# A change to a kernel

A Trainium2 kernel in raw Bass. Each change is traced through the code before it is run; then its result is given, and at the end why.

## The inputs

From the reference program:

~~~python
kernel_name = 'mk_gnn_preln_d2_gnn_r32_d6fd5d'
~~~

The reference program's inputs, by name, type and shape:

~~~text
x: float32 [256, 512]
src: int32 [4352]
dst: int32 [4352]
edge_attr_20: float32 [4352, 20]
edge_attr_4: float32 [4352, 4]
edge_weight: float32 [4352]
L0_gnn_weight: float32 [512, 512]
L0_gnn_bias: float32 [512]
L1_gnn_w_in2f_s: float32 [128, 32]
L1_gnn_w_in2f_v: float32 [128, 32]
L1_gnn_W1: float32 [20, 32]
L1_gnn_b1: float32 [32]
L1_gnn_W2: float32 [32, 192]
L1_gnn_b2: float32 [192]
L1_gnn_w_f2o1_s: float32 [64, 128]
L1_gnn_w_f2o1_v: float32 [64, 128]
L1_gnn_w_f2o2_s: float32 [128, 128]
L1_gnn_w_f2o2_v: float32 [128, 128]
~~~

## The kernel

This version passes the check below. Parts that the changes do not touch are left out, as marked.

~~~python
import concourse.bass as bass
from concourse import mybir
from contextlib import ExitStack
def gnn_preln_kernel(nc, x, idx, dst_row, f_t, yr, w0, bias0, w1, w2, b2, w_in, w_o1s, w_o1vt, w_o2s, w_o2v,
                     eye, iota, ident_iota, out):
    fp32 = mybir.dt.float32
    fp32r = mybir.dt.float32r
    bf16 = mybir.dt.bfloat16
    i32 = mybir.dt.int32
    ALU = mybir.AluOpType
    ACT = mybir.ActivationFunctionType
    P = 128
    N, D = x.shape
    NH = N // P
    KD = D // P
    T = dst_row.shape[1] // P
    E = T * P
    TG = 4
    NG = (T + TG - 1) // TG
    F = w1.shape[1] // TG
    B = w_in.shape[0]
    C = 4 * F
    S = 8
    KF = f_t.shape[0]
    RG = 3
    RW = 4
    RY = 6
    POOL_FILTERS = (0, 1, 3, 4)
    LATE = NG - 1
    WARM = 8
    WAVES = ((0, 2), (2, 6), (6, 12), (12, 20), (20, 28), (28, 32), (32, T))
    LN_EPS = 1e-5
    IS3 = 3.0 ** -0.5
    SB = B ** -0.5
    SF = (2 * F) ** -0.5
    def tiles(g):
        return min(TG, T - TG * g)
    ctx = ExitStack()
    with ctx:
        def sb(name, shape, dt=fp32):
            return ctx.enter_context(nc.sbuf_tensor(name, shape, dt))
        def sem(name):
            return ctx.enter_context(nc.semaphore(name))
# ... lines 44 to 46 left out
        f_sb = sb("f_sb", [KF, NG * P])
# ... lines 48 to 56 left out
        o1s_sb = sb("o1s_sb", [2 * F, B])
        o1vt_sb = sb("o1vt_sb", [B, P])
        o2s_sb = sb("o2s_sb", [B, B])
        o2v_sb = sb("o2v_sb", [B, B])
        id_iota = sb("id_iota", [P, P + NH])
        id_sb, iota_c = id_iota[:, 0:P], id_iota[:, P:P + NH]
        eye_sb = sb("eye_sb", [P, NH, N], bf16)
        idp = sb("idp", [P, 2 * T, 2], bf16)
        iota_r = sb("iota_r", [P, N], bf16)
        idb = sb("idb", [P, P], bf16)
        Os = sb("Os", [P, T, N], bf16)
        OdT = sb("OdT", [P, NH, E])
        Od = OdT[:, 0, :].bitcast(bf16).rearrange("p (t n) -> p t n", t=T)
        OsR = sb("OsR", [P, RG, TG, N], fp32r)
        st6 = sb("st6", [P, NH, 6])
        mv1 = sb("mv1", [P, NH, 2])
        h1 = sb("h1", [P, NH, D])
        h1T = sb("h1T", [P, NH, KD, P])
        xb = sb("xb", [P, NH, D])
        ve = sb("ve", [P, NH])
        neghalf = sb("neghalf", [P, 2 * NH])
        CI = sb("CI", [P, NH, N], bf16)
        A = sb("A", [P, NH, N], fp32r)
        deg = sb("deg", [P, 2 * NH])
        scales = sb("scales", [P, 2 * NH])
        dinv, s1 = scales[:, 0:NH], scales[:, NH:2 * NH]
        hW_hi = sb("hW_hi", [P, NH, D], fp32r)
# ... lines 84 to 86 left out
        sq = sb("sq", [P, NH])
        h2, h2T = h1, h1T
        ve2 = sb("ve2", [P, NH])
        s2 = sb("s2", [P, NH])
        H = sb("H", [P, NH, C])
        za = sb("za", [P, NG * P])
        hX = sb("hX", [P, NG * P], fp32r)
        hY = sb("hY", [P, NG * P], fp32r)
# ... lines 95 to 98 left out
        Wsb = w0_sb
        warmup = sb("warmup", [P, 512], bf16)
        WY = sb("WY", [P, RY, TG, S * F])
        late = dst_bc[:].bitcast(fp32)
        M = late[:, 0:RG * TG * S * F].rearrange("p (o b t n) -> p o b t n", o=RG, b=2, t=TG)
# ... lines 104 to 107 left out
        wc_sb = sb("wc_sb", [P, B])
# ... lines 109 to 112 left out
        bank = [ctx.enter_context(nc.psum_tensor(f"bank{i}", [P, 512], fp32)) for i in range(8)]
        bT = bank[2][:, :].bitcast(bf16)
        (d_x, d_idx, d_iota, d_dst, d_f, d_yr, d_w0, d_b0, d_w1, d_w2, d_b2, d_win, d_o1s, d_o1v, d_o2s, d_o2v, d_id,
         d_eye, d_out) = [sem("dma_" + n) for n in
                         "x idx iota dst f yr w0 b0 w1 w2 b2 win o1s o1v o2s o2v id eye out".split()]
        names = ("half warmup idp idb st mv1 ve h1 tp1 h1T hW "
                 "onehot adj CI CT A degve scales hW_hi hW_lo L0 xb x1 "
                 "h2 neg_h2 tp2 h2T sq ve2 s2 H Hs "
                 "z zabs zexp zln hT hhi hXlo hYlo w2hi w2lo ones b2r b2p W Wsb "
                 "y WYp WYd OdT OsR "
                 "G part prod MA MB MhA MhB MlA MlB MlA_late MlB_late scat "
                 "scatA aggA aggT wc wcs o1 os1 ta te tl rl os1T fin os2 ov o")
        q = {n: sem("s_" + n) for n in names.split()}
        def wave(t):
            return next(i for i, (t0, t1) in enumerate(WAVES) if t0 <= t < t1) + 1
        zb = (bank[2], bank[3], bank[7])
        gbank = (bank[0], bank[1], bank[7])
        fbank = [bank[i] for i in (3, 2, 0, 1, 3, 2, 3, 2, 3)]
        def weighted(g):
            own = [i for i in range(NG) if (i in POOL_FILTERS) == (g in POOL_FILTERS)]
            return q["WYp" if g in POOL_FILTERS else "WYd"], own.index(g) + 1
        def weight_filters(eng, wait_ge, g):
            t0, n = TG * g, tiles(g)
            w = Wsb[:, g % RW, 0:n * P].rearrange("p (t k f) -> p t k f", t=n, k=4)
            wy = WY[:, g % RY, 0:n, :].rearrange("p t (k f) -> p t k f", k=S)
            yv = y[:, t0:t0 + n, 1:4].unsqueeze(3).broadcast_to((P, n, 3, F))
            y0 = y[:, t0:t0 + n, 0:1].unsqueeze(3).broadcast_to((P, n, 2, F))
            wait_ge(q["Wsb"], g + 1)
            wait_ge(q["y"], 1)
            eng.tensor_tensor(wy[:, :, 0:8:4, :], w[:, :, 0:2, :], y0, ALU.mult)
            eng.tensor_tensor(wy[:, :, 1:4, :], w[:, :, 2:3, :].broadcast_to((P, n, 3, F)), yv, ALU.mult)
            eng.tensor_tensor(wy[:, :, 5:8, :], w[:, :, 3:4, :].broadcast_to((P, n, 3, F)), yv,
                              ALU.mult).then_inc(weighted(g)[0], 1)
        block = ctx.enter_context(nc.Block())
        @block.sync
        def _(sp):
            sp.dma_start(idx_sb[:], idx).then_inc(d_idx, 16)
            sp.dma_start(x_sb[:, :, :], x.rearrange("(a p) d -> p a d", p=P)).then_inc(d_x, 16)
            sp.dma_start(w0_sb[:, :, :], w0.rearrange("(k p) n -> p k n", p=P)).then_inc(d_w0, 16)
            sp.dma_start(b0_sb[:], bias0.broadcast_to((P, D))).then_inc(d_b0, 16)
            sp.dma_start(win_sb[:], w_in).then_inc(d_win, 16)
            sp.dma_start(o1s_sb[:], w_o1s).then_inc(d_o1s, 16)
            sp.dma_start(dst_bc[:], dst_row.broadcast_to((P, E))).then_inc(d_dst, 16)
            sp.dma_start(o1vt_sb[:], w_o1vt).then_inc(d_o1v, 16)
            sp.dma_start(o2s_sb[:], w_o2s).then_inc(d_o2s, 16)
            sp.dma_start(o2v_sb[:], w_o2v).then_inc(d_o2v, 16)
            for a in range(NH):
                sp.wait_ge(q["ov"], a + 1)
                sp.dma_start(out[a * P:(a + 1) * P, B:], o_sb[:, a, B:]).then_inc(d_out, 16)
            sp.wait_ge(d_out, 16 * (NH + 1))
        @block.scalar
        def _(act):
            act.dma_start(iota_r[:], iota).then_inc(d_iota, 16)
            act.dma_start(w1_sb[:], w1).then_inc(d_w1, 16)
            act.dma_start(f_sb[:], f_t).then_inc(d_f, 16)
            act.dma_start(id_iota[:], ident_iota).then_inc(d_id, 16)
            act.dma_start(w2_sb[:], w2).then_inc(d_w2, 16)
            act.dma_start(b2_sb[:], b2).then_inc(d_b2, 16)
            act.dma_start(yr_sb[:, :, :], yr).then_inc(d_yr, 16)
            act.dma_start(eye_sb[:, :, :], eye).then_inc(d_eye, 16)
            nc.scalar.preload_act_table_set("natural_log_exp_and_others")
            def absolute(c):
                lo, hi = 512 * c, min(512 * (c + 1), NG * P)
                act.wait_ge(q["z"], c + 1)
                nc.scalar.activation(za[:, lo:hi], zb[c][:, 0:hi - lo], ACT.Abs).then_inc(q["zabs"], 1)
            absolute(0)
            for a in range(NH):
                act.wait_ge(q["tp1"], a + 1)
                nc.scalar.activation(h1T[:, a, :, :], bank[(6, 1)[a]][:, :], ACT.Copy).then_inc(q["h1T"], 1)
            absolute(1)
            absolute(2)
            act.wait_ge(d_w2, 16)
            nc.scalar.activation(w2_hi[:], w2_sb[:], ACT.Copy).then_inc(q["w2hi"], 1)
            act.wait_ge(q["zabs"], 3)
            nc.scalar.activation(za[:], za[:], ACT.Exp, scale=-1.0).then_inc(q["zexp"], 1)
            act.wait_ge(q["zexp"], 1)
            act.wait_ge(q["half"], 1)
            nc.scalar.activation(za[:], za[:], ACT.Ln, bias=warm[:, 0:1], scale=0.5).then_inc(q["zln"], 1)
            act.wait_ge(q["hT"], 3)
            nc.scalar.activation(hX[0:64, :], za[0:64, :], ACT.Copy).then_inc(q["hhi"], 1)
            nc.scalar.activation(hY[64:128, :], za[64:128, :], ACT.Copy).then_inc(q["hhi"], 1)
            def scatter_onehots(g):
                t0, n = TG * g, tiles(g)
                act.wait_ge(q["onehot"], wave(t0 + n - 1))
                if g >= RG:
                    act.wait_ge(q["scat"], g - RG + 1)
                nc.scalar.activation(OsR[:, g % RG, 0:n, :], Os[:, t0:t0 + n, :], ACT.Copy).then_inc(q["OsR"], 1)
            scatter_onehots(0)
            scatter_onehots(1)
            def filters_out(g):
                act.wait_ge(q["W"], g + 1)
                if g == 0:
                    act.wait_ge(q["hW"], NH)
                if g >= RW:
                    act.wait_ge(*weighted(g - RW))
                n = tiles(g)
                nc.scalar.activation(Wsb[:, g % RW, 0:n * P], fbank[g][:, 0:n * P], ACT.Copy).then_inc(q["Wsb"], 1)
            act.wait_ge(q["scales"], 1)
            for a in range(NH):
                act.wait_ge(q["hW"], a + 1)
                nc.scalar.activation(hW_hi[:, a, :], bank[a][:, :], ACT.Copy, scale=s1[:, a:a + 1]).then_inc(q["hW_hi"], 1)
            act.wait_ge(q["x1"], 1)
            nc.scalar.activation(h2[:, 0, :], x1[:, 0, :], ACT.Identity, bias=xsum[:, 0:1],
                                 scale=-float(D)).then_inc(q["neg_h2"], 1)
            for a in range(NH):
                act.wait_ge(q[("neg_h2", "h2")[a]], 1)
                if a > 0:
                    act.wait_ge(q["sq"], a)
                nc.scalar.activation(za[:, 0:D], h2[:, a, :], ACT.Square, accum_out=sq[:, a:a + 1]).then_inc(q["sq"], 1)
            for g in range(4):
                filters_out(g)
            act.wait_ge(q["s2"], 1)
            for a in range(NH):
                act.wait_ge(q["H"], a + 1)
                nc.scalar.activation(H[:, a, :], bank[6 + a][:, 0:C], ACT.Copy, scale=s2[:, a:a + 1]).then_inc(q["Hs"], 1)
            filters_out(4)
            scatter_onehots(2)
            filters_out(5)
            for g in range(NG):
                n = tiles(g)
                o = g % RG
                act.wait_ge(q["MB"], g + 1)
                if g >= RG:
                    act.wait_ge(q["scat"], g - RG + 1)
                nc.scalar.activation(Mh[:, o, 1, 0:n, :], M[:, o, 1, 0:n, :], ACT.Copy).then_inc(q["MhB"], 1)
                act.wait_ge(q["MA"], g + 1)
                nc.scalar.activation(Mh[:, o, 0, 0:n, :], M[:, o, 0, 0:n, :], ACT.Copy).then_inc(q["MhA"], 1)
                if g == 1:
                    act.wait_ge(q["wc"], 1)
                    nc.scalar.activation(wc_sb[:], bank[6][:, 0:B], ACT.Copy, scale=SF * SB).then_inc(q["wcs"], 1)
                if RG <= g + 1 < NG:
                    scatter_onehots(g + 1)
                if g in (0, 1, 3):
                    filters_out({0: 6, 1: 7, 3: 8}[g])
            act.wait_ge(q["scat"], NG)
            nc.scalar.activation(aggT[:, 1, :], bank[5][:, 0:N], ACT.Copy).then_inc(q["aggT"], 1)
            act.wait_ge(q["os1"], 1)
            nc.scalar.activation(ta[:], bank[2][:, 0:N], ACT.Abs, scale=SF).then_inc(q["ta"], 1)
            act.wait_ge(q["ta"], 1)
            nc.scalar.activation(te[:], ta[:], ACT.Exp, scale=-1.0).then_inc(q["te"], 1)
            act.wait_ge(q["te"], 1)
            nc.scalar.activation(ta[:], te[:], ACT.Ln, bias=warm[:, 0:1], scale=0.5).then_inc(q["tl"], 1)
# ... lines 255 to 257 left out
        def _(pool):
            nc.gpsimd.memset(warm[:], 0.5).then_inc(q["half"], 1)
            nc.gpsimd.memset(neghalf[:], -0.5).then_inc(q["half"], 1)
            nc.gpsimd.memset(ones[:], 1.0).then_inc(q["ones"], 1)
            nc.gpsimd.memset(scratch[:], 4.0).then_inc(q["half"], 1)
            pool.wait_ge(q["half"], 3)
            nc.gpsimd.tensor_tensor(scratch[:], scratch[:], neghalf[:], ALU.pow).then_inc(q["half"], 1)
            pool.wait_ge(d_b2, 16)
            nc.gpsimd.tensor_copy(b2p[:], b2_sb[:]).then_inc(q["b2p"], 1)
            pool.wait_ge(q["b2p"], 1)
            nc.gpsimd.tensor_tensor(b2r[:], b2_sb[0:64, :], b2p[0:64, :], ALU.subtract).then_inc(q["b2r"], 1)
            pool.wait_ge(q["b2r"], 1)
            nc.gpsimd.tensor_copy(b2p[0:64, :], b2r[:]).then_inc(q["b2p"], 1)
            pool.wait_ge(q["b2p"], 2)
            nc.gpsimd.tensor_tensor(b2p[0:32, :], b2r[0:32, :], b2p[0:32, :], ALU.subtract).then_inc(q["b2p"], 1)
            pool.wait_ge(q["b2p"], 3)
            pool.wait_ge(q["degve"], 1)
            pool.wait_ge(q["half"], 2)
            nc.gpsimd.tensor_tensor(scales[:], deg[:], neghalf[:], ALU.pow).then_inc(q["scales"], 1)
            pool.wait_ge(d_b0, 16)
            pool.wait_ge(d_x, 16)
            nc.gpsimd.tensor_tensor(xb[:, :, :], x_sb[:, :, :], b0_sb[:].unsqueeze(1).broadcast_to((P, NH, D)),
                                    ALU.add).then_inc(q["xb"], 1)
            pool.wait_ge(d_yr, 16)
            nc.gpsimd.tensor_tensor(y[:, :, :], yr_sb[:, :, 0:4], yr_sb[:, :, 4:5].broadcast_to((P, T, 4)),
                                    ALU.mult).then_inc(q["y"], 1)
            weight_filters(nc.gpsimd, pool.wait_ge, 0)
            pool.wait_ge(q["sq"], NH)
            nc.gpsimd.tensor_scalar(ve2[:], sq[:], B / D, LN_EPS * D * D * B, ALU.mult, ALU.add).then_inc(q["ve2"], 1)
            pool.wait_ge(q["ve2"], 1)
            nc.gpsimd.tensor_tensor(s2[:], ve2[:], neghalf[:, 0:NH], ALU.pow).then_inc(q["s2"], 1)
            weight_filters(nc.gpsimd, pool.wait_ge, 1)
            weight_filters(nc.gpsimd, pool.wait_ge, 3)
            weight_filters(nc.gpsimd, pool.wait_ge, 4)
            for g in range(LATE):
                n = tiles(g)
                o = g % RG
                pool.wait_ge(q["MhB"], g + 1)
                if g >= RG:
                    pool.wait_ge(q["scat"], g - RG + 1)
                nc.gpsimd.tensor_tensor(Ml[:, o, 1, 0:n, :], M[:, o, 1, 0:n, :], Mh[:, o, 1, 0:n, :].bitcast(fp32),
                                        ALU.subtract).then_inc(q["MlB"], 1)
                if g < LATE - 1:
                    pool.wait_ge(q["MhA"], g + 1)
                    nc.gpsimd.tensor_tensor(Ml[:, o, 0, 0:n, :], M[:, o, 0, 0:n, :], Mh[:, o, 0, 0:n, :].bitcast(fp32),
                                            ALU.subtract).then_inc(q["MlA"], 1)
        @block.vector
        def _(dve):
            def onehots(w):
                t0, t1 = WAVES[w]
                n = t1 - t0
                nodes = iota_r[:].rearrange("p (h k) -> p h k", k=2).unsqueeze(1).broadcast_to((P, n, P, 2))
                for first, into in ((0, Os), (T, Od)):
                    of_edge = idp[:, first + t0:first + t1, :].unsqueeze(2).broadcast_to((P, n, P, 2))
                    last = nc.vector.tensor_tensor(into[:, t0:t1, :].rearrange("p t (h k) -> p t h k", k=2), nodes, of_edge,
                                                   ALU.is_equal)
                last.then_inc(q["onehot"], 1)
            nc.vector.memset(warmup[:], 0.0).then_inc(q["warmup"], 1)
            dve.wait_ge(d_idx, 16)
            nc.vector.tensor_copy(idp[:, :, :], idx_sb[:, :].unsqueeze(2).broadcast_to((P, 2 * T, 2))).then_inc(q["idp"], 1)
# ... lines 318 to 322 left out
            for a in range(NH):
                nc.vector.bn_stats(st6[:, a, :], x_sb[:, a, :]).then_inc(q["st"], 1)
                dve.wait_ge(q["st"], a + 1)
                nc.vector.bn_aggr(mv1[:, a, :], st6[:, a, :]).then_inc(q["mv1"], 1)
                dve.wait_ge(q["mv1"], a + 1)
                nc.vector.tensor_scalar(h1[:, a, :], x_sb[:, a, :], mv1[:, a, 0:1], 0.0, ALU.subtract,
                                        ALU.max).then_inc(q["h1"], 1)
            nc.vector.tensor_scalar(ve[:], mv1[:, :, 1], LN_EPS, None, ALU.add).then_inc(q["ve"], 1)
            onehots(2)
            onehots(3)
            dve.wait_ge(d_id, 16)
            nc.vector.tensor_copy(idb[:], id_sb).then_inc(q["idb"], 1)
            dve.wait_ge(q["w2hi"], 1)
            nc.vector.tensor_tensor(w2_lo[:], w2_sb[:], w2_hi[:].bitcast(fp32), ALU.subtract).then_inc(q["w2lo"], 1)
            dve.wait_ge(d_o1s, 16)
            nc.vector.tensor_scalar(o1s_sb[F:2 * F, :], o1s_sb[F:2 * F, :], IS3, None, ALU.mult).then_inc(q["o1"], 1)
            dve.wait_ge(q["zln"], 1)
            for c in range(3):
                lo, hi = 512 * c, min(512 * (c + 1), NG * P)
                nc.vector.scalar_tensor_tensor(za[:, lo:hi], zb[c][:, 0:hi - lo], 0.0, za[:, lo:hi],
                                               ALU.max, ALU.add).then_inc(q["hT"], 1)
            onehots(4)
            onehots(5)
            onehots(6)
            dve.wait_ge(q["adj"], 1)
            dve.wait_ge(d_eye, 16)
            for a in range(NH):
                nc.vector.scalar_tensor_tensor(CI[:, a, :], bank[4 + a][:, 0:N], 1.0, eye_sb[:, a, :], ALU.min,
                                               ALU.add).then_inc(q["CI"], 1)
            dve.wait_ge(q["CT"], 1)
            for a in range(NH):
# ... lines 354 to 359 left out
            def node_onehots(a, c):
                lo, hi = c * E // 2, (c + 1) * E // 2
                nc.vector.tensor_scalar(OdT[:, a, lo:hi], dst_bc[:, lo:hi], iota_c[:, a:a + 1], None,
                                        ALU.is_equal).then_inc(q["OdT"], 1)
            dve.wait_ge(q["hhi"], 2)
            nc.vector.tensor_tensor(hX[64:128, :], za[0:64, :], hX[0:64, :].bitcast(fp32), ALU.subtract).then_inc(q["hXlo"], 1)
            for a in range(NH):
                dve.wait_ge(q["hW_hi"], a + 1)
                nc.vector.scalar_tensor_tensor(hW_lo[:, a, :], bank[a][:, :], s1[:, a:a + 1],
                                               hW_hi[:, a, :].bitcast(fp32), ALU.mult, ALU.subtract).then_inc(q["hW_lo"], 1)
            nc.vector.tensor_tensor(hY[0:64, :], za[64:128, :], hY[64:128, :].bitcast(fp32), ALU.subtract).then_inc(q["hYlo"], 1)
            dve.wait_ge(d_dst, 16)
            node_onehots(0, 0)
            dve.wait_ge(q["xb"], 1)
            for a in range(NH):
                dve.wait_ge(q["L0"], a + 1)
                nc.vector.scalar_tensor_tensor(x1[:, a, :], bank[4 + a][:, :], dinv[:, a:a + 1], xb[:, a, :], ALU.mult,
                                               ALU.add, accum_out=xsum[:, a:a + 1]).then_inc(q["x1"], 1)
            dve.wait_ge(q["x1"], 2)
            nc.vector.tensor_scalar(h2[:, 1, :], x1[:, 1, :], float(D), xsum[:, 1:2], ALU.mult,
                                    ALU.subtract).then_inc(q["h2"], 1)
            for a in range(NH):
                dve.wait_ge(q["tp2"], a + 1)
                nc.vector.tensor_scalar(h2T[:, a, :, :], bank[6 + a][:, :].rearrange("p (k n) -> p k n", k=KD),
                                        (-1.0, 1.0)[a], 0.0, ALU.mult, ALU.max).then_inc(q["h2T"], 1)
            node_onehots(1, 0)
            node_onehots(0, 1)
            node_onehots(1, 1)
            weight_filters(nc.vector, dve.wait_ge, 2)
            for g in range(NG):
                n, o = tiles(g), g % RG
                G = gbank[o][:, 0:n * C].rearrange("p (t c f) -> p t c f", t=n, c=4)
# ... lines 392 to 405 left out
                nc.vector.tensor_tensor(mA[:, :, 0:4:2, :], sn.broadcast_to((P, n, 2, F)), wy[:, :, 0:2, :], ALU.mult)
                nc.vector.tensor_tensor(mA[:, :, 3, :], G[:, :, 1, :], wy[:, :, 4, :], ALU.mult).then_inc(q["prod"], 1)
                dve.wait_ge(q["part"], g + 1)
                nc.vector.tensor_reduce(mA[:, :, 1, :], tc.rearrange("p t c f -> p t f c"), mybir.AxisListType.X,
                                        ALU.add).then_inc(q["MA"], 1)
                if 1 <= g <= 4:
                    weight_filters(nc.vector, dve.wait_ge, g + 4)
            for g, b, rounded, left in ((LATE - 1, 0, "MhA", "MlA_late"), (LATE, 0, "MhA", "MlA_late"),
                                        (LATE, 1, "MhB", "MlB_late")):
                o, n = g % RG, tiles(g)
# ... lines 416 to 438 left out
        def _(pe):
# ... lines 440 to 442 left out
            def adjacency(ts):
                for t in ts:
                    pe.wait_ge(q["onehot"], wave(t))
                    for a in range(NH):
                        last = nc.tensor.matmul(bank[4 + a][:, 0:N], Os[:, t, a * P:(a + 1) * P], Od[:, t, :],
                                                start=(t == 0), stop=(t == T - 1))
                if t == T - 1:
                    last.then_inc(q["adj"], 1)
            adjacency(range(0, 2))
            pe.wait_ge(d_f, 16)
            pe.wait_ge(d_w1, 16)
            def hidden(c):
                lo, hi = 512 * c, min(512 * (c + 1), NG * P)
                nc.tensor.matmul(zb[c][:, 0:hi - lo], w1_sb[:], f_sb[:, lo:hi], start=True, stop=True).then_inc(q["z"], 1)
            hidden(0)
            adjacency(range(2, 6))
            hidden(1)
            pe.wait_ge(d_id, 16)
            for a in range(NH):
                pe.wait_ge(q["h1"], a + 1)
                for k in range(KD):
                    last = nc.tensor.transpose(bank[(6, 1)[a]][:, k * P:(k + 1) * P], h1[:, a, k * P:(k + 1) * P], id_sb)
                last.then_inc(q["tp1"], 1)
                if a == 0:
                    adjacency(range(6, 9))
            hidden(2)
            pe.wait_ge(d_w0, 16)
            def first_layer(a, k0, k1):
                pe.wait_ge(q["h1T"], a + 1)
                for k in range(k0, k1):
                    last = nc.tensor.matmul(bank[a][:, :], h1T[:, a, k, :], w0_sb[:, k, :], start=(k == 0), stop=(k == KD - 1))
                if k1 == KD:
                    last.then_inc(q["hW"], 1)
            def filters(g):
                n = tiles(g)
                if g == 0:
                    pe.wait_ge(q["hXlo"], 1)
                    pe.wait_ge(q["hYlo"], 1)
                    pe.wait_ge(q["w2lo"], 1)
                    pe.wait_ge(q["b2p"], 3)
                    pe.wait_ge(q["ones"], 1)
                if g == 1:
                    pe.wait_ge(q["A"], NH)
                before = [i for i in range(g) if fbank[i] is fbank[g]]
                if before:
                    pe.wait_ge(q["Wsb"], before[-1] + 1)
                ps = fbank[g][:, 0:n * P]
                nc.tensor.matmul(ps, ones[:], b2p[:].unsqueeze(1).broadcast_to((96, n, P)), start=True, stop=False)
                for i, stack in enumerate((hX, hY)[0:n // 2]):
                    for part in (w2_hi, w2_lo):
                        last = nc.tensor.matmul(ps[:, 2 * P * i:2 * P * (i + 1)], stack[:, g * P:(g + 1) * P], part[:],
                                                start=False, stop=(2 * i + 2 == n and part is w2_lo))
                last.then_inc(q["W"], 1)
            adjacency(range(9, 12))
            first_layer(0, 0, KD)
            adjacency(range(12, T))
            first_layer(1, 0, 1)
            pe.wait_ge(q["idb"], 1)
            pe.wait_ge(q["CI"], NH)
            for a in range(NH):
                for b in range(NH):
                    last = nc.tensor.transpose(bT[:, a * N + b * P:a * N + (b + 1) * P], CI[:, b, a * P:(a + 1) * P], idb[:])
            last.then_inc(q["CT"], 1)
            first_layer(1, 1, KD)
            for p, (part, ready) in enumerate(((hW_hi, "hW_hi"), (hW_lo, "hW_lo"))):
                for b in range(NH):
                    pe.wait_ge(q[ready], b + 1)
                    for a in range(NH):
                        last = nc.tensor.matmul(bank[4 + a][:, :], A[:, b, a * P:(a + 1) * P], part[:, b, :],
                                                start=(b == 0 and p == 0), stop=(b == NH - 1 and p == 1))
                        if b == NH - 1 and p == 1:
                            last.then_inc(q["L0"], 1)
            filters(0)
            filters(1)
            filters(2)
            def transposes(a):
                pe.wait_ge(q[("neg_h2", "h2")[a]], 1)
                for k in range(4):
                    src = h2[:, a, 0:B] if k == 0 else h2[:, a, B:].rearrange("p (b c) -> p c b", c=3)[:, k - 1, :]
                    last = nc.tensor.transpose(bank[6 + a][:, k * P:(k + 1) * P], src, id_sb)
                last.then_inc(q["tp2"], 1)
            def node_channels(a):
                pe.wait_ge(q["h2T"], a + 1)
                for k in range(4):
                    w = win_sb[:, 0:F] if k == 0 else win_sb[:, F:2 * F]
                    last = nc.tensor.matmul(bank[6 + a][:, k * F:(k + 1) * F], h2T[:, a, k, :], w, start=True, stop=True)
                last.then_inc(q["H"], 1)
            transposes(0)
            transposes(1)
            filters(3)
            pe.wait_ge(d_win, 16)
            node_channels(0)
            node_channels(1)
            filters(4)
            filters(5)
            def gather(g):
                if g == 0:
                    pe.wait_ge(q["OdT"], NH)
                    pe.wait_ge(q["Hs"], NH)
                if (TG * g + tiles(g)) * P > E // 2:
                    pe.wait_ge(q["OdT"], 2 * NH)
                if gbank[g % RG] in fbank:
                    pe.wait_ge(q["Wsb"], max(i for i in range(NG) if fbank[i] is gbank[g % RG]) + 1)
                if g >= RG:
                    pe.wait_ge(q["prod"], g - RG + 1)
                for j in range(tiles(g)):
                    t = TG * g + j
                    for a in range(NH):
                        last = nc.tensor.matmul(gbank[g % RG][:, j * C:(j + 1) * C], OdT[:, a, t * P:(t + 1) * P], H[:, a, :],
                                                start=(a == 0), stop=(a == NH - 1))
                last.then_inc(q["G"], 1)
            def scatter(g):
                pe.wait_ge(q["OsR"], g + 1)
                for b in (1, 0) if g < LATE else (0, 1):
                    if g == LATE:
                        pe.wait_ge(q[("MlA_late", "MlB_late")[b]], 2 - b)
                    elif (g, b) == (LATE - 1, 0):
                        pe.wait_ge(q["MlA_late"], 1)
                    else:
                        pe.wait_ge(q[("MlA", "MlB")[b]], g + 1)
                    for j in range(tiles(g)):
                        t = TG * g + j
                        for part in (Mh, Ml):
                            last = nc.tensor.matmul(bank[4 + b][:, 0:N], part[:, g % RG, b, j, :], OsR[:, g % RG, j, :],
                                                    start=(t == 0 and part is Mh), stop=(t == T - 1 and part is Ml))
                    if g == LATE and b == 0:
                        last.then_inc(q["scatA"], 1)
                last.then_inc(q["scat"], 1)
            LAG = 2
            for g in range(NG + LAG):
                if g < NG:
                    gather(g)
                    if g in (0, 1, 3):
                        filters({0: 6, 1: 7, 3: 8}[g])
                if g == LAG:
                    pe.wait_ge(d_o1v, 16)
                    pe.wait_ge(d_o2v, 16)
                    nc.tensor.matmul(bank[6][:, 0:B], o1vt_sb[:], o2v_sb[:], start=True, stop=True).then_inc(q["wc"], 1)
                if g >= LAG:
                    scatter(g - LAG)
            pe.wait_ge(q["aggA"], 1)
            pe.wait_ge(q["o1"], 1)
            nc.tensor.matmul(bank[2][:, 0:N], o1s_sb[:], aggT[0:64, 0, :], start=True, stop=True).then_inc(q["os1"], 1)
            pe.wait_ge(q["aggT"], 1)
            pe.wait_ge(q["wcs"], 1)
# ... lines 588 to 598 left out
def kernel(x, src, dst, edge_attr_20, edge_attr_4, edge_weight, L0_gnn_weight, L0_gnn_bias, L1_gnn_w_in2f_s,
# ... lines 600 to 606 left out
    P, TG = 128, 4
    E, R = g["edge_attr_20"].shape
    F = g["L1_gnn_W1"].shape[1]
    T = E // P
    NG = -(-T // TG)
    N = g["x"].shape[0]
    def edges_on_partitions(a):
        return np.ascontiguousarray(np.moveaxis(a.reshape(T, P, *a.shape[1:]), 0, 1))
# ... lines 615 to 631 left out
    eye = np.zeros((P, N // P, N), bf)
# ... lines 633 to 657 left out
    args = [nc.dram_tensor(k, v.shape, mybir.dt.from_np(v.dtype), kind="ExternalInput").ap() for k, v in arrays.items()]
    out = nc.dram_tensor("out", g["x"].shape, mybir.dt.float32, kind="ExternalOutput").ap()
# ... lines 660 to 663 left out
~~~

## The check

Each version is built for the chip and then run in the instruction-level simulator with its race detector on. The run must end, and the outputs must be finite and agree with the reference within bounds. A version can fail by a data race, a semaphore race, a deadlock, NaN or inf, wrong values, a read of memory that it has not written, or a refusal by the build. The simulator fills memory that was never written with NaN and refuses most reads of bytes that still belong to an earlier tile.

## Change 1, to the kernel above

~~~diff
--- before.py
+++ after.py
@@ -23,9 +23,8 @@
     S = 8
     KF = f_t.shape[0]
     RG = 3
-    RW = 4
     RY = 6
-    POOL_FILTERS = (0, 1, 3, 4)
+    EARLY = 2
     LATE = NG - 1
     WARM = 8
     WAVES = ((0, 2), (2, 6), (6, 12), (12, 20), (20, 28), (28, 32), (32, T))
@@ -63,7 +62,6 @@
         eye_sb = sb("eye_sb", [P, NH, N], bf16)
         idp = sb("idp", [P, 2 * T, 2], bf16)
         iota_r = sb("iota_r", [P, N], bf16)
-        idb = sb("idb", [P, P], bf16)
         Os = sb("Os", [P, T, N], bf16)
         OdT = sb("OdT", [P, NH, E])
         Od = OdT[:, 0, :].bitcast(bf16).rearrange("p (t n) -> p t n", t=T)
@@ -115,11 +113,11 @@
         (d_x, d_idx, d_iota, d_dst, d_f, d_yr, d_w0, d_b0, d_w1, d_w2, d_b2, d_win, d_o1s, d_o1v, d_o2s, d_o2v, d_id,
          d_eye, d_out) = [sem("dma_" + n) for n in
                          "x idx iota dst f yr w0 b0 w1 w2 b2 win o1s o1v o2s o2v id eye out".split()]
-        names = ("half warmup idp idb st mv1 ve h1 tp1 h1T hW "
+        names = ("half warmup idp st mv1 ve h1 tp1 h1T hW "
                  "onehot adj CI CT A degve scales hW_hi hW_lo L0 xb x1 "
-                 "h2 neg_h2 tp2 h2T sq ve2 s2 H Hs "
+                 "h2 neg_h2 tp2 h2T0 h2T sq ve2 s2 H Hs "
                  "z zabs zexp zln hT hhi hXlo hYlo w2hi w2lo ones b2r b2p W Wsb "
-                 "y WYp WYd OdT OsR "
+                 "y WY0 WY OdT OsR "
                  "G part prod MA MB MhA MhB MlA MlB MlA_late MlB_late scat "
                  "scatA aggA aggT wc wcs o1 os1 ta te tl rl os1T fin os2 ov o")
         q = {n: sem("s_" + n) for n in names.split()}
@@ -127,17 +125,21 @@
             return next(i for i, (t0, t1) in enumerate(WAVES) if t0 <= t < t1) + 1
         zb = (bank[2], bank[3], bank[7])
         gbank = (bank[0], bank[1], bank[7])
-        fbank = [bank[i] for i in (3, 2, 0, 1, 3, 2, 3, 2, 3)]
+        fbank = [bank[(3, 2, 6)[g % 3]] for g in range(NG)]
         def weighted(g):
-            own = [i for i in range(NG) if (i in POOL_FILTERS) == (g in POOL_FILTERS)]
-            return q["WYp" if g in POOL_FILTERS else "WYd"], own.index(g) + 1
+            return (q["WY0"], g + 1) if g < EARLY else (q["WY"], g - EARLY + 1)
         def weight_filters(eng, wait_ge, g):
-            t0, n = TG * g, tiles(g)
-            w = Wsb[:, g % RW, 0:n * P].rearrange("p (t k f) -> p t k f", t=n, k=4)
+            n = tiles(g)
+            if g < EARLY:
+                wait_ge(q["Wsb"], g + 1)
+                w = Wsb[:, g, 0:n * P].rearrange("p (t k f) -> p t k f", t=n, k=4)
+            else:
+                wait_ge(q["W"], g + 1)
+                w = fbank[g][:, 0:n * P].rearrange("p (t k f) -> p t k f", t=n, k=4)
+            t0 = TG * g
             wy = WY[:, g % RY, 0:n, :].rearrange("p t (k f) -> p t k f", k=S)
             yv = y[:, t0:t0 + n, 1:4].unsqueeze(3).broadcast_to((P, n, 3, F))
             y0 = y[:, t0:t0 + n, 0:1].unsqueeze(3).broadcast_to((P, n, 2, F))
-            wait_ge(q["Wsb"], g + 1)
             wait_ge(q["y"], 1)
             eng.tensor_tensor(wy[:, :, 0:8:4, :], w[:, :, 0:2, :], y0, ALU.mult)
             eng.tensor_tensor(wy[:, :, 1:4, :], w[:, :, 2:3, :].broadcast_to((P, n, 3, F)), yv, ALU.mult)
@@ -149,6 +151,7 @@
             sp.dma_start(idx_sb[:], idx).then_inc(d_idx, 16)
             sp.dma_start(x_sb[:, :, :], x.rearrange("(a p) d -> p a d", p=P)).then_inc(d_x, 16)
             sp.dma_start(w0_sb[:, :, :], w0.rearrange("(k p) n -> p k n", p=P)).then_inc(d_w0, 16)
+            sp.dma_start(eye_sb[:, :, :], eye).then_inc(d_eye, 16)
             sp.dma_start(b0_sb[:], bias0.broadcast_to((P, D))).then_inc(d_b0, 16)
             sp.dma_start(win_sb[:], w_in).then_inc(d_win, 16)
             sp.dma_start(o1s_sb[:], w_o1s).then_inc(d_o1s, 16)
@@ -163,24 +166,23 @@
         @block.scalar
         def _(act):
             act.dma_start(iota_r[:], iota).then_inc(d_iota, 16)
+            act.dma_start(f_sb[:], f_t).then_inc(d_f, 16)
             act.dma_start(w1_sb[:], w1).then_inc(d_w1, 16)
-            act.dma_start(f_sb[:], f_t).then_inc(d_f, 16)
             act.dma_start(id_iota[:], ident_iota).then_inc(d_id, 16)
             act.dma_start(w2_sb[:], w2).then_inc(d_w2, 16)
+            nc.scalar.preload_act_table_set("natural_log_exp_and_others")
             act.dma_start(b2_sb[:], b2).then_inc(d_b2, 16)
             act.dma_start(yr_sb[:, :, :], yr).then_inc(d_yr, 16)
-            act.dma_start(eye_sb[:, :, :], eye).then_inc(d_eye, 16)
-            nc.scalar.preload_act_table_set("natural_log_exp_and_others")
             def absolute(c):
                 lo, hi = 512 * c, min(512 * (c + 1), NG * P)
                 act.wait_ge(q["z"], c + 1)
                 nc.scalar.activation(za[:, lo:hi], zb[c][:, 0:hi - lo], ACT.Abs).then_inc(q["zabs"], 1)
             absolute(0)
+            absolute(1)
+            absolute(2)
             for a in range(NH):
                 act.wait_ge(q["tp1"], a + 1)
                 nc.scalar.activation(h1T[:, a, :, :], bank[(6, 1)[a]][:, :], ACT.Copy).then_inc(q["h1T"], 1)
-            absolute(1)
-            absolute(2)
             act.wait_ge(d_w2, 16)
             nc.scalar.activation(w2_hi[:], w2_sb[:], ACT.Copy).then_inc(q["w2hi"], 1)
             act.wait_ge(q["zabs"], 3)
@@ -197,20 +199,14 @@
                 if g >= RG:
                     act.wait_ge(q["scat"], g - RG + 1)
                 nc.scalar.activation(OsR[:, g % RG, 0:n, :], Os[:, t0:t0 + n, :], ACT.Copy).then_inc(q["OsR"], 1)
+            act.wait_ge(q["scales"], 1)
+            for a in range(NH):
+                act.wait_ge(q["hW"], a + 1)
+                nc.scalar.activation(hW_hi[:, a, :], bank[a][:, :], ACT.Copy, scale=s1[:, a:a + 1]).then_inc(q["hW_hi"], 1)
             scatter_onehots(0)
             scatter_onehots(1)
-            def filters_out(g):
-                act.wait_ge(q["W"], g + 1)
-                if g == 0:
-                    act.wait_ge(q["hW"], NH)
-                if g >= RW:
-                    act.wait_ge(*weighted(g - RW))
-                n = tiles(g)
-                nc.scalar.activation(Wsb[:, g % RW, 0:n * P], fbank[g][:, 0:n * P], ACT.Copy).then_inc(q["Wsb"], 1)
-            act.wait_ge(q["scales"], 1)
-            for a in range(NH):
-                act.wait_ge(q["hW"], a + 1)
-                nc.scalar.activation(hW_hi[:, a, :], bank[a][:, :], ACT.Copy, scale=s1[:, a:a + 1]).then_inc(q["hW_hi"], 1)
+            act.wait_ge(q["wc"], 1)
+            nc.scalar.activation(wc_sb[:], bank[6][:, 0:B], ACT.Copy, scale=SF * SB).then_inc(q["wcs"], 1)
             act.wait_ge(q["x1"], 1)
             nc.scalar.activation(h2[:, 0, :], x1[:, 0, :], ACT.Identity, bias=xsum[:, 0:1],
                                  scale=-float(D)).then_inc(q["neg_h2"], 1)
@@ -219,15 +215,18 @@
                 if a > 0:
                     act.wait_ge(q["sq"], a)
                 nc.scalar.activation(za[:, 0:D], h2[:, a, :], ACT.Square, accum_out=sq[:, a:a + 1]).then_inc(q["sq"], 1)
-            for g in range(4):
-                filters_out(g)
+                if a == 0:
+                    act.wait_ge(q["tp2"], 1)
+                    nc.scalar.activation(h2T[:, 0, :, :], bank[6][:, :], ACT.Relu, scale=-1.0).then_inc(q["h2T0"], 1)
+            for g in range(EARLY):
+                act.wait_ge(q["W"], g + 1)
+                nc.scalar.activation(Wsb[:, g, :], fbank[g][:, :], ACT.Copy).then_inc(q["Wsb"], 1)
             act.wait_ge(q["s2"], 1)
             for a in range(NH):
                 act.wait_ge(q["H"], a + 1)
-                nc.scalar.activation(H[:, a, :], bank[6 + a][:, 0:C], ACT.Copy, scale=s2[:, a:a + 1]).then_inc(q["Hs"], 1)
-            filters_out(4)
+                nc.scalar.activation(H[:, a, :], bank[4][:, a * C:(a + 1) * C], ACT.Copy,
+                                     scale=s2[:, a:a + 1]).then_inc(q["Hs"], 1)
             scatter_onehots(2)
-            filters_out(5)
             for g in range(NG):
                 n = tiles(g)
                 o = g % RG
@@ -237,13 +236,8 @@
                 nc.scalar.activation(Mh[:, o, 1, 0:n, :], M[:, o, 1, 0:n, :], ACT.Copy).then_inc(q["MhB"], 1)
                 act.wait_ge(q["MA"], g + 1)
                 nc.scalar.activation(Mh[:, o, 0, 0:n, :], M[:, o, 0, 0:n, :], ACT.Copy).then_inc(q["MhA"], 1)
-                if g == 1:
-                    act.wait_ge(q["wc"], 1)
-                    nc.scalar.activation(wc_sb[:], bank[6][:, 0:B], ACT.Copy, scale=SF * SB).then_inc(q["wcs"], 1)
                 if RG <= g + 1 < NG:
                     scatter_onehots(g + 1)
-                if g in (0, 1, 3):
-                    filters_out({0: 6, 1: 7, 3: 8}[g])
             act.wait_ge(q["scat"], NG)
             nc.scalar.activation(aggT[:, 1, :], bank[5][:, 0:N], ACT.Copy).then_inc(q["aggT"], 1)
             act.wait_ge(q["os1"], 1)
@@ -262,6 +256,10 @@
             nc.gpsimd.memset(scratch[:], 4.0).then_inc(q["half"], 1)
             pool.wait_ge(q["half"], 3)
             nc.gpsimd.tensor_tensor(scratch[:], scratch[:], neghalf[:], ALU.pow).then_inc(q["half"], 1)
+            pool.wait_ge(q["half"], 4)
+            pool.wait_ge(d_o1s, 16)
+            nc.gpsimd.tensor_scalar(o1s_sb[F:2 * F, :], o1s_sb[F:2 * F, :], IS3, 0.0, ALU.mult, ALU.add).then_inc(q["o1"], 1)
+            pool.wait_ge(q["o1"], 1)
             pool.wait_ge(d_b2, 16)
             nc.gpsimd.tensor_copy(b2p[:], b2_sb[:]).then_inc(q["b2p"], 1)
             pool.wait_ge(q["b2p"], 1)
@@ -281,14 +279,12 @@
             pool.wait_ge(d_yr, 16)
             nc.gpsimd.tensor_tensor(y[:, :, :], yr_sb[:, :, 0:4], yr_sb[:, :, 4:5].broadcast_to((P, T, 4)),
                                     ALU.mult).then_inc(q["y"], 1)
-            weight_filters(nc.gpsimd, pool.wait_ge, 0)
             pool.wait_ge(q["sq"], NH)
             nc.gpsimd.tensor_scalar(ve2[:], sq[:], B / D, LN_EPS * D * D * B, ALU.mult, ALU.add).then_inc(q["ve2"], 1)
             pool.wait_ge(q["ve2"], 1)
             nc.gpsimd.tensor_tensor(s2[:], ve2[:], neghalf[:, 0:NH], ALU.pow).then_inc(q["s2"], 1)
-            weight_filters(nc.gpsimd, pool.wait_ge, 1)
-            weight_filters(nc.gpsimd, pool.wait_ge, 3)
-            weight_filters(nc.gpsimd, pool.wait_ge, 4)
+            for g in range(EARLY):
+                weight_filters(nc.gpsimd, pool.wait_ge, g)
             for g in range(LATE):
                 n = tiles(g)
                 o = g % RG
@@ -328,22 +324,15 @@
                 nc.vector.tensor_scalar(h1[:, a, :], x_sb[:, a, :], mv1[:, a, 0:1], 0.0, ALU.subtract,
                                         ALU.max).then_inc(q["h1"], 1)
             nc.vector.tensor_scalar(ve[:], mv1[:, :, 1], LN_EPS, None, ALU.add).then_inc(q["ve"], 1)
-            onehots(2)
-            onehots(3)
-            dve.wait_ge(d_id, 16)
-            nc.vector.tensor_copy(idb[:], id_sb).then_inc(q["idb"], 1)
+            for w in range(2, len(WAVES)):
+                onehots(w)
             dve.wait_ge(q["w2hi"], 1)
             nc.vector.tensor_tensor(w2_lo[:], w2_sb[:], w2_hi[:].bitcast(fp32), ALU.subtract).then_inc(q["w2lo"], 1)
-            dve.wait_ge(d_o1s, 16)
-            nc.vector.tensor_scalar(o1s_sb[F:2 * F, :], o1s_sb[F:2 * F, :], IS3, None, ALU.mult).then_inc(q["o1"], 1)
             dve.wait_ge(q["zln"], 1)
             for c in range(3):
                 lo, hi = 512 * c, min(512 * (c + 1), NG * P)
                 nc.vector.scalar_tensor_tensor(za[:, lo:hi], zb[c][:, 0:hi - lo], 0.0, za[:, lo:hi],
                                                ALU.max, ALU.add).then_inc(q["hT"], 1)
-            onehots(4)
-            onehots(5)
-            onehots(6)
             dve.wait_ge(q["adj"], 1)
             dve.wait_ge(d_eye, 16)
             for a in range(NH):
@@ -363,13 +352,14 @@
                                         ALU.is_equal).then_inc(q["OdT"], 1)
             dve.wait_ge(q["hhi"], 2)
             nc.vector.tensor_tensor(hX[64:128, :], za[0:64, :], hX[0:64, :].bitcast(fp32), ALU.subtract).then_inc(q["hXlo"], 1)
+            nc.vector.tensor_tensor(hY[0:64, :], za[64:128, :], hY[64:128, :].bitcast(fp32), ALU.subtract).then_inc(q["hYlo"], 1)
             for a in range(NH):
                 dve.wait_ge(q["hW_hi"], a + 1)
                 nc.vector.scalar_tensor_tensor(hW_lo[:, a, :], bank[a][:, :], s1[:, a:a + 1],
                                                hW_hi[:, a, :].bitcast(fp32), ALU.mult, ALU.subtract).then_inc(q["hW_lo"], 1)
-            nc.vector.tensor_tensor(hY[0:64, :], za[64:128, :], hY[64:128, :].bitcast(fp32), ALU.subtract).then_inc(q["hYlo"], 1)
             dve.wait_ge(d_dst, 16)
             node_onehots(0, 0)
+            node_onehots(1, 0)
             dve.wait_ge(q["xb"], 1)
             for a in range(NH):
                 dve.wait_ge(q["L0"], a + 1)
@@ -378,14 +368,12 @@
             dve.wait_ge(q["x1"], 2)
             nc.vector.tensor_scalar(h2[:, 1, :], x1[:, 1, :], float(D), xsum[:, 1:2], ALU.mult,
                                     ALU.subtract).then_inc(q["h2"], 1)
-            for a in range(NH):
-                dve.wait_ge(q["tp2"], a + 1)
-                nc.vector.tensor_scalar(h2T[:, a, :, :], bank[6 + a][:, :].rearrange("p (k n) -> p k n", k=KD),
-                                        (-1.0, 1.0)[a], 0.0, ALU.mult, ALU.max).then_inc(q["h2T"], 1)
-            node_onehots(1, 0)
+            dve.wait_ge(q["tp2"], 2)
+            nc.vector.tensor_scalar(h2T[:, 1, :, :], bank[7][:, :].rearrange("p (k n) -> p k n", k=KD), 0.0, None,
+                                    ALU.max).then_inc(q["h2T"], 1)
             node_onehots(0, 1)
             node_onehots(1, 1)
-            weight_filters(nc.vector, dve.wait_ge, 2)
+            weight_filters(nc.vector, dve.wait_ge, EARLY)
             for g in range(NG):
                 n, o = tiles(g), g % RG
                 G = gbank[o][:, 0:n * C].rearrange("p (t c f) -> p t c f", t=n, c=4)
@@ -408,8 +396,8 @@
                 dve.wait_ge(q["part"], g + 1)
                 nc.vector.tensor_reduce(mA[:, :, 1, :], tc.rearrange("p t c f -> p t f c"), mybir.AxisListType.X,
                                         ALU.add).then_inc(q["MA"], 1)
-                if 1 <= g <= 4:
-                    weight_filters(nc.vector, dve.wait_ge, g + 4)
+                if EARLY + 1 + g < NG:
+                    weight_filters(nc.vector, dve.wait_ge, EARLY + 1 + g)
             for g, b, rounded, left in ((LATE - 1, 0, "MhA", "MlA_late"), (LATE, 0, "MhA", "MlA_late"),
                                         (LATE, 1, "MhB", "MlB_late")):
                 o, n = g % RG, tiles(g)
@@ -454,18 +442,16 @@
             def hidden(c):
                 lo, hi = 512 * c, min(512 * (c + 1), NG * P)
                 nc.tensor.matmul(zb[c][:, 0:hi - lo], w1_sb[:], f_sb[:, lo:hi], start=True, stop=True).then_inc(q["z"], 1)
-            hidden(0)
             adjacency(range(2, 6))
-            hidden(1)
+            for c in range(3):
+                hidden(c)
             pe.wait_ge(d_id, 16)
             for a in range(NH):
                 pe.wait_ge(q["h1"], a + 1)
                 for k in range(KD):
                     last = nc.tensor.transpose(bank[(6, 1)[a]][:, k * P:(k + 1) * P], h1[:, a, k * P:(k + 1) * P], id_sb)
                 last.then_inc(q["tp1"], 1)
-                if a == 0:
-                    adjacency(range(6, 9))
-            hidden(2)
+            adjacency(range(6, 12))
             pe.wait_ge(d_w0, 16)
             def first_layer(a, k0, k1):
                 pe.wait_ge(q["h1T"], a + 1)
@@ -483,9 +469,12 @@
                     pe.wait_ge(q["ones"], 1)
                 if g == 1:
                     pe.wait_ge(q["A"], NH)
-                before = [i for i in range(g) if fbank[i] is fbank[g]]
-                if before:
-                    pe.wait_ge(q["Wsb"], before[-1] + 1)
+                if g == 2:
+                    pe.wait_ge(q["h2T0"], 1)
+                if 3 <= g < 3 + EARLY:
+                    pe.wait_ge(q["Wsb"], g - 2)
+                elif g >= 3 + EARLY:
+                    pe.wait_ge(*weighted(g - 3))
                 ps = fbank[g][:, 0:n * P]
                 nc.tensor.matmul(ps, ones[:], b2p[:].unsqueeze(1).broadcast_to((96, n, P)), start=True, stop=False)
                 for i, stack in enumerate((hX, hY)[0:n // 2]):
@@ -493,17 +482,15 @@
                         last = nc.tensor.matmul(ps[:, 2 * P * i:2 * P * (i + 1)], stack[:, g * P:(g + 1) * P], part[:],
                                                 start=False, stop=(2 * i + 2 == n and part is w2_lo))
                 last.then_inc(q["W"], 1)
-            adjacency(range(9, 12))
-            first_layer(0, 0, KD)
+            first_layer(0, 0, 2)
             adjacency(range(12, T))
-            first_layer(1, 0, 1)
-            pe.wait_ge(q["idb"], 1)
+            first_layer(0, 2, KD)
             pe.wait_ge(q["CI"], NH)
             for a in range(NH):
                 for b in range(NH):
-                    last = nc.tensor.transpose(bT[:, a * N + b * P:a * N + (b + 1) * P], CI[:, b, a * P:(a + 1) * P], idb[:])
+                    last = nc.tensor.transpose(bT[:, a * N + b * P:a * N + (b + 1) * P], CI[:, b, a * P:(a + 1) * P], eye_sb[:, 0, 0:P])
             last.then_inc(q["CT"], 1)
-            first_layer(1, 1, KD)
+            first_layer(1, 0, KD)
             for p, (part, ready) in enumerate(((hW_hi, "hW_hi"), (hW_lo, "hW_lo"))):
                 for b in range(NH):
                     pe.wait_ge(q[ready], b + 1)
@@ -512,37 +499,39 @@
                                                 start=(b == 0 and p == 0), stop=(b == NH - 1 and p == 1))
                         if b == NH - 1 and p == 1:
                             last.then_inc(q["L0"], 1)
+            pe.wait_ge(d_o1v, 16)
+            pe.wait_ge(d_o2v, 16)
+            nc.tensor.matmul(bank[6][:, 0:B], o1vt_sb[:], o2v_sb[:], start=True, stop=True).then_inc(q["wc"], 1)
             filters(0)
             filters(1)
-            filters(2)
             def transposes(a):
                 pe.wait_ge(q[("neg_h2", "h2")[a]], 1)
+                if a == 0:
+                    pe.wait_ge(q["wcs"], 1)
                 for k in range(4):
                     src = h2[:, a, 0:B] if k == 0 else h2[:, a, B:].rearrange("p (b c) -> p c b", c=3)[:, k - 1, :]
                     last = nc.tensor.transpose(bank[6 + a][:, k * P:(k + 1) * P], src, id_sb)
                 last.then_inc(q["tp2"], 1)
             def node_channels(a):
-                pe.wait_ge(q["h2T"], a + 1)
+                pe.wait_ge(q[("h2T0", "h2T")[a]], 1)
                 for k in range(4):
                     w = win_sb[:, 0:F] if k == 0 else win_sb[:, F:2 * F]
-                    last = nc.tensor.matmul(bank[6 + a][:, k * F:(k + 1) * F], h2T[:, a, k, :], w, start=True, stop=True)
+                    last = nc.tensor.matmul(bank[4][:, a * C + k * F:a * C + (k + 1) * F], h2T[:, a, k, :], w, start=True, stop=True)
                 last.then_inc(q["H"], 1)
             transposes(0)
             transposes(1)
-            filters(3)
             pe.wait_ge(d_win, 16)
             node_channels(0)
+            filters(2)
             node_channels(1)
+            filters(3)
             filters(4)
-            filters(5)
             def gather(g):
                 if g == 0:
                     pe.wait_ge(q["OdT"], NH)
                     pe.wait_ge(q["Hs"], NH)
                 if (TG * g + tiles(g)) * P > E // 2:
                     pe.wait_ge(q["OdT"], 2 * NH)
-                if gbank[g % RG] in fbank:
-                    pe.wait_ge(q["Wsb"], max(i for i in range(NG) if fbank[i] is gbank[g % RG]) + 1)
                 if g >= RG:
                     pe.wait_ge(q["prod"], g - RG + 1)
                 for j in range(tiles(g)):
@@ -572,12 +561,8 @@
             for g in range(NG + LAG):
                 if g < NG:
                     gather(g)
-                    if g in (0, 1, 3):
-                        filters({0: 6, 1: 7, 3: 8}[g])
-                if g == LAG:
-                    pe.wait_ge(d_o1v, 16)
-                    pe.wait_ge(d_o2v, 16)
-                    nc.tensor.matmul(bank[6][:, 0:B], o1vt_sb[:], o2v_sb[:], start=True, stop=True).then_inc(q["wc"], 1)
+                    if 5 <= g + 4 < NG and g >= 1:
+                        filters(g + 4)
                 if g >= LAG:
                     scatter(g - LAG)
             pe.wait_ge(q["aggA"], 1)
~~~

### Trace

1. The diff, hunk by hunk.
- Constants: `RW` and `POOL_FILTERS` go, `EARLY = 2` comes. `idb` and its semaphore go; `h2T0`, `WY0`, `WY` replace `WYp`, `WYd`.
- `fbank` becomes banks 3, 2, 6 by g % 3. `weight_filters` reads `Wsb` for g < 2 and `fbank[g]` in PSUM otherwise.
- The `eye` load moves to SP; ACT's loads and table preload are reordered; `absolute(0..2)` come before the `h1T` copies.
- ACT: the `hW_hi` copies move ahead of `scatter_onehots`; the `wc_sb` copy moves early; a Relu from bank 6 writes `h2T[:, 0]`; two `Wsb` copies; `H` is read from `bank[4][:, a * C:(a + 1) * C]`; `filters_out` goes.
- Pool: takes the `o1s_sb` scaling; weights only g = 0, 1.
- DVE: all one-hot waves come early; `hYlo` and `node_onehots(1, 0)` move up; only `h2T[:, 1]` stays; it weights g = 2 to 8.
- PE: `hidden`, `adjacency` and `first_layer` are reordered; new waits in `filters`; the transposes use `eye_sb[:, 0, 0:P]`; the `wc` matmul moves early; `node_channels` writes bank 4; the `Wsb` wait in `gather` goes; `filters(g + 4)` for g = 1..4.

2. Shapes. The old `fbank` has 9 entries, so NG = 9 and `NG * P` = 1152. `n * P` is split as (t, k=4, f), so F = 32 and C = 128. `bank[(6, 1)[a]]` gives NH = 2. In bank 4, node half 0 takes columns 0..127 and half 1 takes 128..255.

3. Early PE and ACT order. `hidden(0..2)` write banks 2, 3, 7 after the waits on `d_f`, `d_w1`; ACT reads each after `q["z"] >= c + 1`. DVE reads those banks after `zln`, which follows `zabs >= 3`. Is there a cycle? DVE's `h1` and waves need no PE result. `w2hi` follows `tp1`, which needs only `h1`. `adjacency(range(12, T))` needs waves now issued before the `w2hi` wait. No cycle forms here.

4. Banks 0 and 1. `first_layer(1, 0, KD)` writes bank 1 after `h1T >= 2`, the copy out of bank 1. The split group in bank 0 has only bank 4, 5 matmuls in between, so its written-bits stay set.

5. `eye_sb` as identity. PE waits `CI >= NH`; DVE raised `CI` after `wait_ge(d_eye, 16)`, so the load has landed. Its dtype is bf16, as `idb` was. The lines that fill `eye` are left out.

6. `o1s_sb` on Pool. An SBUF operand on partitions 32..63, read after `d_o1s >= 16`; PE reads it after `q["o1"] >= 1`. `o1` has one increment. The `half >= 4` wait is met by Pool's four increments. Closed by those waits.

7. Bank 6 in turn. ACT's `h1T` copy of a = 0 finished before `first_layer(0, ...)` passed `h1T >= 1`, and the `wc` matmul comes later on PE. ACT copies it after `q["wc"]`. `transposes(0)` waits `wcs >= 1`. The Relu waits `tp2 >= 1`, and `filters(2)` waits `h2T0 >= 1` before writing bank 6 again. Does the Relu overwrite live `h1T`? `h2T` aliases `h1T`, whose readers are matmuls issued before the `tp2` transposes; the Trainium skill, "PSUM — Partial Sum Buffer", states that matmuls complete in program order. relu(−x) equals the old max(−1·x, 0).

8. Filter ring. `filters(3)` (bank 3) waits `Wsb >= 1`; `filters(4)` (bank 2) waits `Wsb >= 2`; `filters(5)` (bank 6) waits `weighted(2)` = `WY >= 1`; `filters(8)` (bank 2) waits `weighted(5)` = `WY >= 4`. DVE raises `WY` for g = 2, then 3..8 at loop trips 0..5, so g maps to count g − 1. The increment sits on the last of three DVE reads of the bank. DVE's `tensor_tensor` has one PSUM input, which is legal; Pool reads only `Wsb`. Trip 2 needs `W >= 6`, given by `filters(5)` after `gather(1)`, which needs `WY >= 1`, raised before the loop. Trip 5 needs `W >= 9` from `filters(8)` after `gather(4)`, needing trip 2. The ring does not stall.

9. Removed waits. `filters_out(0)` held `hW >= NH` for `Wsb` aliasing `w0_sb`; ACT now waits `hW >= a + 1` for both halves earlier in its own stream. The `Wsb` wait in `gather` guarded banks 0, 1, which `fbank` no longer uses. `WY` slot reuse: g = 6 writes slot 0 at trip 3, after DVE's trip-0 reads, three trips back on the same queue; the waits at the loop head are left out.

10. `OdT` counts. The order (0,0), (1,0), (0,1), (1,1) is unchanged, so `OdT >= NH` still means both halves of c = 0.

11. Bank 4 against the `x1` read. `node_channels(0)` waits `h2T0`, which follows `tp2`, `neg_h2` and ACT's `x1 >= 1`, the DVE read of bank 4. The overwrite is ordered.

12. Bank 4 between the two node halves. PE runs `node_channels(0)`, `filters(2)`, `node_channels(1)`. The first raises `H` to 1. ACT then runs `act.wait_ge(q["H"], 1)` and reads `bank[4][:, 0:128]`, raising `Hs`. `node_channels(1)` writes `bank[4][:, 128:256]` on all 128 partitions. Is that write ordered with ACT's read? Its only wait is `pe.wait_ge(q["h2T"], 1)`, raised by DVE. `filters(2)` waits `h2T0`, raised by ACT before its `H` copies. PE first waits `Hs` in `gather(0)`, after both. So the write does not follow the read. In the other direction, ACT's read of a = 0 waits `s2 >= 1`, `W >= 2` and `H >= 1`; `s2` descends from `sq >= NH`, `W >= 2` from `filters(1)`; none follows `node_channels(1)`, which raises `H` to 2. So the read does not follow the write either. The Trainium skill's PSUM page states that two engines on the same bank and quadrant collide even at disjoint columns, and that guards go by bank. Before the change the halves used banks 6 and 7, one each. The pair is an unordered TensorE write and ScalarE read of bank 4.

13. Later uses. `scatter(0)` writes bank 4 after `gather(0)` passed `Hs >= NH`. The `start=True` matmuls in bank 4 clear bits, not data, so half 0's values survive. `gather(2)` writes bank 7 after `node_channels(1)` waited on DVE's `h2T` read. `os1` writes bank 2 after `scatter(8)`, which depends on DVE work issued after weighting g = 7.

14. Weighing. No deadlock, illegal operand or semaphore miscount appears in the printed lines. The one fault is step 12: the two accesses to bank 4 lack an ordering edge on every schedule. The columns are disjoint, so a byte-only detector would stay silent, but the check counts a PSUM bank conflict as a data race. The forecast is a data race on bank 4 between `node_channels(1)` and ACT's first `H` copy.

Verdict before the run: it fails with a data race (chance of passing: 17 in 100).

### Result

The version failed with a data race.

~~~text
PsumBankConflict: PSUM bank conflict (core 0): Activation READ(bank4) and the earlier PE WRITE(bank4) both use PSUM bank 4, partitions 0-31, and nothing orders them: the earlier instruction is PE instruction #139 and engine Activation is only synchronized with PE instructions through #130.
Prior Instruction I-699 :  PE Matmult out=[dt.float32@bank4_set+224:[[512, 128], [1, 32]]] in=[dt.float32@win_sb_set+32:[[64, 128], [1, 32]], dt.float32@h1T_set+896:[[1024, 128], [1, 128]]] start_tensor_calc=True stop_tensor_calc=True tile_size=(128, 128) tile_position=(0, 0)  update:S[s_H]++1
Current Instruction I-124 : ACT Activation wait:S[s_H]>=1 out=[dt.float32@H_set:[[256, 128], [1, 128]]] in=[dt.float32@bank4_set:[[512, 128], [1, 128]], 0, dt.float32@s2_set:[[2, 128], [1, 1]], 0] func=ActivationFunctionType.Copy  update:S[s_Hs]++1
~~~

## Trying a fix

Step 12: I-699 at `bank4_set+224` is `node_channels(1)`, k = 3; I-124 is ACT's a = 0 copy, released by `S[s_H]>=1`. ACT is synchronized only through PE #130, not #139. Both copies must wait for both halves, keeping the shared bank.

~~~diff
--- before.py
+++ after.py
@@ -224,5 +224,5 @@
             act.wait_ge(q["s2"], 1)
             for a in range(NH):
-                act.wait_ge(q["H"], a + 1)
+                act.wait_ge(q["H"], NH)
                 nc.scalar.activation(H[:, a, :], bank[4][:, a * C:(a + 1) * C], ACT.Copy,
                                      scale=s2[:, a:a + 1]).then_inc(q["Hs"], 1)
~~~

With `H >= 2`, ACT reads bank 4 only after `node_channels(1)`, and `gather(0)` waits `Hs >= NH` before later PE writes. The new risk is a cycle: PE reaches that count needing `h2T0`, raised earlier by ACT, `h2T` from DVE, and `d_win`, none behind the `H` copies. `filters(3)`, which needs `Wsb`, comes later. Columns and counts stay valid. A fault in left-out lines, hidden until now, is the remaining risk. Chance of passing: 87 in 100.

The patched version passed the check.

The pass confirms that waiting for `H >= NH` orders the a = 0 copy after `node_channels(1)` and that no cycle forms in the simulator; the patched version was not run on a chip. It cures the fault and keeps the shared bank. The a = 0 copy may no longer run before `node_channels(1)`, which `H >= 1` alone allowed. The "must" of the try is too strong: a PE wait for `Hs >= 1` before `node_channels(1)` would order the pair too, with the a = 0 copy still waiting for `H >= 1`.

## Why change 1 failed

The rule is on the Trainium skill page "PSUM — Partial Sum Buffer": two engines on one bank × quadrant collide even at disjoint columns. Before the change `bank[6 + a]` gave each half its own bank, and that alone protected the pair. A chip would be harmed whenever the two overlap: that page gives `PSUM_COLLISION`, status 1004 and mostly wrong reads.

The trace in hindsight. Step 12 decided it, with the right pair and rule.

Step 8 is false at "`filters(8)` (bank 2)": 8 % 3 = 2 selects bank 6. The wait `WY >= 4` still guards it, since g = 5 also used bank 6.

Step 3 is false at "`tp1`, which needs only `h1`": `pe.wait_ge(d_id, 16)` and the earlier `onehot`, `d_f` and `d_w1` waits also precede it. No cycle follows from them.

Steps 5 (`eye` contents) and 9 (`WY` slot reuse) rested on left-out lines. The patched version keeps both and passes, which settles them in the simulator only. The message bears out step 14's reading of the check: the detector reports disjoint columns of one bank. The trace named no second fault, and the run of the patched version showed none.

To carry over. When a change packs two matmul outputs into column ranges of one PSUM bank, check that each ScalarE or VectorE access to one range is ordered, directly or through other waits, against the matmuls that write the other range in the same 32-partition quadrants. A wait on the reader's own producer does not order the read against matmuls issued after that producer.
